# A change to a kernel

A Trainium2 kernel in raw Bass. Each change is traced through the code before it is run; then its result is given, and at the end why.

## The inputs

From the reference program:

~~~python
kernel_name = 'mk_decoder_preln_d1_seqx_r8_e6a80b'
~~~

The reference program's inputs, by name, type and shape:

~~~text
x: float32 [8, 128, 256]
ctx_2048: float32 [8, 128, 256]
L0_attn_wq_codes: float32 [256, 2048]
L0_attn_wq_scales: float32 [8, 2048]
L0_attn_bq: float32 [2048]
L0_attn_wk_codes: float32 [256, 2048]
L0_attn_wk_scales: float32 [8, 2048]
L0_attn_bk: float32 [2048]
L0_attn_wv_codes: float32 [256, 2048]
L0_attn_wv_scales: float32 [8, 2048]
L0_attn_bv: float32 [2048]
L0_attn_wo_codes: float32 [2048, 256]
L0_attn_wo_scales: float32 [64, 256]
L0_attn_bo: float32 [256]
L0_xattn_time_decay: float32 [256]
L0_xattn_time_first: float32 [256]
L0_ffn_W1: float32 [7, 256, 256]
L0_ffn_Wg: float32 [7, 256, 256]
L0_ffn_W2: float32 [7, 256, 256]
L0_ffn_Ws1: float32 [256, 256]
L0_ffn_Wsg: float32 [256, 256]
L0_ffn_Ws2: float32 [256, 256]
L0_ffn_gate_w: float32 [256, 7]
L0_ffn_gate_b: float32 [7]
L0_ffn_biases: float32 [7]
~~~

## The kernel

This version passes the check below. Parts that the changes do not touch are left out, as marked.

~~~python
from contextlib import ExitStack
import concourse.bass as bass
from concourse import mybir
F32 = mybir.dt.float32
F32R = mybir.dt.float32r
ALU = mybir.AluOpType
ACT = mybir.ActivationFunctionType
AX = mybir.AxisListType
P = 128
NB, S, D = 8, 128, 256
HALF = 4
T = HALF * S
NH, DH = 16, 128
KT = D // P
NE, TOPK = 7, 3
EXP = NE + 1
BLK = 32
STEPS = 2 * NH
UNITS = 2 * EXP
PW = KT * 3 * 2 * DH
OW = 2 * D
HW = KT * 2 * D
SEG = S + 1
EPS = 1e-5
EMPTY = -1e38
RESET = -2e38
SCALE = float(DH) ** -0.5
C_BQ, C_BK, C_BV, C_DECAY, C_FIRST, C_GATE = 0, NH, 2 * NH, 3 * NH, 3 * NH + KT, 3 * NH + 2 * KT
C_ALL = C_GATE + KT * NE
R_BO, R_GB, R_BIAS = 0, D, D + NE
R_ALL = D + 2 * NE
PASSES = ((0, 0), (0, 1), (1, 0))
def need(eng, sem, count):
    if not (isinstance(count, int) and count <= 0):
        eng.wait_ge(sem, count)
def live(i, n):
    return not isinstance(i, int) or 0 <= i < n
STAGES = {
    "stats_a": (1, -3), "norm_a": (2, 0), "keys_T": (2, 0), "k_copy": (2, 1),
    "uk_add": (3, 1), "maxima": (5, 2), "decayed": (5, 2), "exponents": (5, 2), "exp_12": (6, 4),
    "exp_34": (7, 4), "values": (7, 4), "scans": (8, 6), "sums": (10, 8), "inverse_1": (11, 8),
    "inverse_2": (13, 9), "outputs_T": (14, 10), "add_y": (15, 11), "norm_b": (16, 13), "x3_T": (16, 13),
    "x3_copies": (17, 14), "gate_logits": (17, 14), "x3_split": (17, 14), "logits": (18, 15),
}
EARLY = ("stats_a", "norm_a", "keys_T", "k_copy")
ATTENTION_AT = {0: (36, 36), 1: (40, 44)}
EXPERTS_AT = {2: (4, 4), 3: (8, 16)}
GATE_PARTS = (2, 7, 6)
GATE_STEPS = sum(GATE_PARTS)
def beside(table, clock, stages, now):
    for pr, starts in table.items():
        for name, stage in stages.items():
            if STAGES[name][clock] + starts[name not in EARLY] == now:
                stage(pr)
def beside_attention(stages, m, s):
    beside(ATTENTION_AT, 0, stages, 2 * m + s)
def beside_experts(stages, u, s):
    beside(EXPERTS_AT, 1, stages, 4 * u + s)
def decoder_layer(nc, x_in, ctx_in, wqkv, sqkv, wo, so, wup, wdown, consts, rows, out):
    with ExitStack() as stack:
        def sb(name, shape, dt=F32):
            return stack.enter_context(nc.sbuf_tensor(name, shape, dt))
        def bank(name):
            return stack.enter_context(nc.psum_tensor(name, [P, 512], F32))
        def sem(name):
            return stack.enter_context(nc.semaphore(name))
        x = sb("x", [P, NB, D])
        ctxT = sb("ctxT", [P, KT, NB * S])
        cst = sb("cst", [P, C_ALL])
        row = sb("row", [P, R_ALL])
        ident = sb("ident", [P, P])
        xnT = [[sb(f"xnT{h}{s}", [P, KT, T], F32R) for s in "hl"] for h in range(2)]
        x3T = [[sb(f"x3T{h}{s}", [P, KT, T], F32R) for s in "hl"] for h in range(2)]
        w_st = [sb(f"w_st{i}", [P, PW]) for i in range(2)]
        s_st = [sb(f"s_st{i}", [P, PW]) for i in range(2)]
        wo_st = [sb(f"wo_st{i}", [P, OW]) for i in range(2)]
        so_st = [sb(f"so_st{i}", [P, OW]) for i in range(2)]
        w_s = [[sb(f"w_s{i}{s}", [P, PW], F32R) for s in "hl"] for i in range(2)]
        wo_s = [[sb(f"wo_s{i}{s}", [P, OW], F32R) for s in "hl"] for i in range(2)]
        q_s = [sb(f"q{s}", [P, T], F32R) for s in "hl"]
# ... lines 81 to 94 left out
        mhalf = sb("mhalf", [P, 2])
        segs = lambda name, n=1: sb(name, [P, n * KT * 2, SEG])
        decay, pp, ap, bp, vp = (segs(n) for n in ("decay", "pp", "ap", "bp", "vp"))
        kp = [segs(f"kp{i}") for i in range(2)]
        dd, ee = segs("dd", 4), segs("ee", 4)
        wneg = sb("wneg", [P, KT])
        uk, tq, num, den = (sb(n, [P, KT * 2, S]) for n in ("uk", "tq", "num", "den"))
# ... lines 102 to 115 left out
        first_in, first_mul, first_hi, first_lo = (
            [sem(f"first_{n}{c}") for c in "qkv"] for n in ("in", "mul", "hi", "lo"))
        cst_in, row_in, ctx_in_s = sem("cst_in"), sem("row_in"), sem("ctx_in")
        w_in = [sem(f"w_in{i}") for i in range(2)]
        wo_in = [sem(f"wo_in{i}") for i in range(2)]
        stored = sem("stored")
        w_mul, w_hi, w_lo, wo_mul, wo_hi, wo_lo = (sem(n) for n in (
            "w_mul", "w_hi", "w_lo", "wo_mul", "wo_hi", "wo_lo"))
        q_psum, k_psum, v_psum, s_psum, t_psum, o_psum, wo_psum = (sem(n) for n in (
            "q_psum", "k_psum", "v_psum", "s_psum", "t_psum", "o_psum", "wo_psum"))
        q_hi, k_hi, q_lo, k_lo, v_cp, e_done, pt_cp, o_hi, o_lo = (sem(n) for n in (
            "q_hi", "k_hi", "q_lo", "k_lo", "v_cp", "e_done", "pt_cp", "o_hi", "o_lo"))
        s_max, n_max, r_inv, p_norm, wo_add = (sem(n) for n in (
            "s_max", "n_max", "r_inv", "p_norm", "wo_add"))
        ln_st, ln_mv, ln_ve, ln_rs, ln_x = ([sem(f"{n}_{a}") for a in "ab"] for n in (
            "ln_st", "ln_mv", "ln_ve", "ln_rs", "ln_x"))
        ln_T = sem("ln_T")
        xn_hi, xn_lo, x_bo = sem("xn_hi"), sem("xn_lo"), sem("x_bo")
        idn, consts_done, pads, wneg_s, dec_s = (sem(n) for n in (
            "idn", "consts_done", "pads", "wneg", "dec"))
        k_cp, uk_cp, p_scan, t_cp, q_max, d12_sub, d34_sub, e12_exp, e34_exp, v_mul, a_scan, b_scan = (sem(n) for n in (
            "k_cp", "uk_cp", "p_scan", "t_cp", "q_max", "d12_sub", "d34_sub", "e12_exp", "e34_exp", "v_mul", "a_scan", "b_scan"))
        n1_s, n2_s, d1_s, num_s, den_s, rec_s, y_s, y_psum, x2_s = (sem(n) for n in (
# ... lines 139 to 144 left out
        def qkv(i, s, kt, mat, a, b):
            at = (mat * KT + kt) * 2 * DH
            return w_s[i][s][:, at + a:at + b]
        def by_block(scales):
            rows_, n = scales.shape
            return scales.rearrange("b (o n) -> b o n", o=1).broadcast_to([rows_, BLK, n])
        def matrix(t, mat):
            return t[:, mat * PW // 3:(mat + 1) * PW // 3]
        def up(i, s, kt, mat, mt):
            at = (kt * 2 + mat) * D + mt * P
            return w_s[i][s][:, at:at + P]
        def seg(t, i=0):
            return t[:, i * 2 * KT:(i + 1) * 2 * KT, 1:SEG]
        def before(t, i=0):
            return t[:, i * 2 * KT:(i + 1) * 2 * KT, 0:S]
        def flat(t, i=0):
            return t[:, i * 2 * KT:(i + 1) * 2 * KT, :].rearrange("p s t -> p (s t)")
        def b_bank(pr):
            return aux if pr < 2 else t_ps
        block = stack.enter_context(nc.Block())
        @block.sync
        def _(sp):
            def load_w(p, i, g):
                need(sp, w_lo, p - 2)
                sp.dma_start(w_st[i][:], wqkv[g]).then_inc(w_in[i], 16)
                sp.dma_start(s_st[i][:], by_block(sqkv[g])).then_inc(w_in[i], 16)
            def load_wo(p, i, g):
                need(sp, wo_lo, p - 1)
                sp.dma_start(wo_st[i][:], wo[g]).then_inc(wo_in[i], 16)
                sp.dma_start(so_st[i][:], by_block(so[g])).then_inc(wo_in[i], 16)
            def load_up(u, i, e):
                need(sp, w_lo, NH + u - 2)
                sp.dma_start(w_st[i][:, 0:HW], wup[e]).then_inc(w_in[i], 16)
            def load_down(u, i, e):
                need(sp, wo_lo, NH + u - 1)
                sp.dma_start(wo_st[i][:], wdown[e]).then_inc(wo_in[i], 16)
            sp.dma_start(x[:, 0:2, :], x_in[:, 0:2, :]).then_inc(x_in_s[0], 16)
            for mat in range(3):
                sp.dma_start(matrix(w_st[0], mat), matrix(wqkv[0], mat)).then_inc(first_in[mat], 16)
            load_wo(0, 0, 0)
            load_w(1, 1, 1)
# ... lines 186 to 188 left out
            for h in range(2):
                def two_pairs(t):
                    for k in range(2):
                        load_w(8 * h + 2 * t + 2 + k, k, 2 * t + 2 + k)
                        load_wo(8 * h + 2 * t + 1 + k, (1 + k) % 2, 2 * t + 1 + k)
# ... lines 194 to 196 left out
                if h == 0:
                    sp.dma_start(ctxT[:], ctx_in).then_inc(ctx_in_s, 16)
                    load_w(8, 0, 0)
                    load_wo(7, 1, 7)
# ... lines 201 to 226 left out
        def _(pool):
            def mul_w(p, i, it):
                need(pool, w_in[i], 32 * (it + i))
                pool.tensor_tensor(w_st[i][:], w_st[i][:], s_st[i][:], ALU.mult).then_inc(w_mul, 1)
            def lo_w(p, i, n=PW):
                need(pool, w_hi, p)
                pool.tensor_tensor(w_s[i][1][:, 0:n], w_st[i][:, 0:n], w_s[i][0][:, 0:n].bitcast(F32),
                                   ALU.subtract).then_inc(w_lo, 1)
            def mul_wo(p, i, it):
                need(pool, wo_in[i], 32 * (it + 1))
                pool.tensor_tensor(wo_st[i][:], wo_st[i][:], so_st[i][:], ALU.mult).then_inc(wo_mul, 1)
            def lo_wo(p, i):
                need(pool, wo_hi, p + 1)
                pool.tensor_tensor(wo_s[i][1][:], wo_st[i][:], wo_s[i][0][:].bitcast(F32),
                                   ALU.subtract).then_inc(wo_lo, 1)
            def rstd_of(a, k):
                need(pool, ln_ve[a], k + 1)
                need(pool, ln_x[a], k)
                pool.tensor_tensor(rstd[a][:], veps[a][:], mhalf[:], ALU.pow).then_inc(ln_rs[a], 1)
            def add_bo(pr, b):
                need(pool, ln_x[0], pr + 1)
                if pr == 0:
                    pool.wait_ge(row_in, 16)
                bo = row[:, R_BO:R_BO + D].rearrange("p (o d) -> p o d", o=1).broadcast_to([P, 2, D])
                pool.tensor_tensor(x[:, b:b + 2, :], x[:, b:b + 2, :], bo, ALU.add).then_inc(x_bo, 1)
            def exponents(pr):
                need(pool, q_max, pr + 1)
                need(pool, t_cp, pr + 1)
                need(pool, e34_exp, pr)
                pool.tensor_tensor(seg(dd, 2), seg(dd, 2), seg(pp), ALU.subtract)
                pool.tensor_tensor(seg(dd, 3), seg(kp[pr % 2]), seg(pp), ALU.subtract).then_inc(d34_sub, 1)
            def values(pr):
                b = 2 * pr
                if pr == 0:
                    pool.wait_ge(ctx_in_s, 16)
                need(pool, e34_exp, pr + 1)
                for ct in range(KT):
                    v = ctxT[:, ct, b * S:(b + 2) * S].rearrange("p (b t) -> p b t", b=2)
                    i = pool.tensor_tensor(vp[:, 2 * ct:2 * ct + 2, 1:SEG],
                                           ee[:, 6 * KT + 2 * ct:6 * KT + 2 * ct + 2, 1:SEG], v, ALU.mult)
                i.then_inc(v_mul, 1)
                need(pool, y_psum, pr)
                for ct in range(KT):
                    v = ctxT[:, ct, b * S:(b + 2) * S].rearrange("p (b t) -> p b t", b=2)
                    i = pool.tensor_tensor(num[:, 2 * ct:2 * ct + 2, :],
                                           ee[:, 2 * KT + 2 * ct:2 * KT + 2 * ct + 2, 1:SEG], v, ALU.mult)
                i.then_inc(n2_s, 1)
                need(pool, a_scan, pr + 1)
                pool.tensor_tensor(uk[:], seg(ee, 0), before(ap), ALU.mult).then_inc(n1_s, 1)
                need(pool, b_scan, pr + 1)
                need(pool, rec_s, 2 * pr)
                pool.tensor_tensor(den[:], seg(ee, 0), before(bp), ALU.mult).then_inc(d1_s, 1)
            def lo_x3(pr):
                h, c = pr // 2, 2 * S * (pr % 2)
                need(pool, x3_hi, pr + 1)
                pool.tensor_tensor(x3T[h][1][:, :, c:c + 2 * S], x3f[:],
                                   x3T[h][0][:, :, c:c + 2 * S].bitcast(F32),
                                   ALU.subtract).then_inc(x3_lo, 1)
            pool.memset(mhalf[:], -0.5).then_inc(idn, 1)
            pool.memset(ident[:], 0.0).then_inc(idn, 1)
            pool.memset(tri[:], 1.0).then_inc(idn, 1)
            pool.wait_ge(idn, 3)
            pool.affine_select(out=ident[:], in_=ident[:], compare_op=ALU.not_equal, fill=1.0, base=0,
                               pattern=[[-1, P]], channel_multiplier=1).then_inc(idn, 1)
            pool.affine_select(out=tri[:], in_=tri[:], compare_op=ALU.is_gt, fill=0.0, base=0,
                               pattern=[[1, NE], [-1, NE]], channel_multiplier=0).then_inc(idn, 1)
            rstd_of(0, 0)
            rstd_of(0, 1)
            pool.wait_ge(first_in[2], 32)
            v0 = matrix(w_st[0], 2)
            pool.tensor_tensor(v0, v0, matrix(s_st[0], 2), ALU.mult).then_inc(first_mul[2], 1)
            pool.wait_ge(first_hi[2], 1)
            pool.tensor_tensor(matrix(w_s[0][1], 2), v0, matrix(w_s[0][0], 2).bitcast(F32),
                               ALU.subtract).then_inc(first_lo[2], 1)
            mul_wo(0, 0, 0)
            mul_w(1, 1, 0)
            def turn(it, sides=None):
                for k in range(2):
                    p = 2 * it + 1 + k
                    lo_w(p, (1 + k) % 2, HW if isinstance(p, int) and p == NH else PW)
                    if sides:
                        sides(4 * it + 2 * k, 0)
                    if live(p + 1, NH):
                        mul_w(p + 1, k % 2, it + 1)
                    if sides:
                        sides(4 * it + 2 * k, 1)
                    lo_wo(p - 1, k)
                    if sides:
                        sides(4 * it + 2 * k + 1, 0)
                    if live(p, NH):
                        mul_wo(p, (1 + k) % 2, it + k)
                    if sides:
                        sides(4 * it + 2 * k + 1, 1)
            def first_norms(m, s):
                if m < 2 and s == 1:
                    add_bo(m, 2 * m)
                elif (m, s) == (1, 0):
                    rstd_of(0, 2)
                elif (m, s) == (2, 1):
                    rstd_of(0, 3)
            def half_1_bias(m, s):
                if m in (NH, NH + 1) and s == 1:
                    add_bo(2 + m - NH, HALF + 2 * (m - NH))
            stages = {
                "stats_a": lambda pr: rstd_of(0, 4 + pr), "exponents": exponents, "values": values,
                "add_y": lambda pr: rstd_of(1, pr), "x3_split": lo_x3,
            }
            turn(0, first_norms)
            with pool.Fori(1, 4) as it:
                turn(it)
            for t in range(4, 8):
                turn(t, lambda m, s: (half_1_bias(m, s), beside_attention(stages, m, s)))
            def unit(u, k, sides=None):
                if live(u + 1, UNITS):
                    lo_w(NH + u + 1, (k + 1) % 2, HW)
                if sides:
                    sides(u, 0)
                lo_wo(NH + u, k)
                if sides:
                    for s in range(1, 4):
                        sides(u, s)
            for u in range(EXP):
                unit(u, u % 2, lambda u, s: beside_experts(stages, u, s))
            unit(8, 0)
            unit(9, 1)
# ... lines 352 to 357 left out
        def _(act):
            def ln1_hi(pr, h, hp_):
                need(act, ln_T, pr + 1)
                act.copy(xnT[h][0][:, :, 2 * S * hp_:2 * S * (hp_ + 1)],
                         aux[:].rearrange("p (k t) -> p k t", k=KT)).then_inc(xn_hi, 1)
            def softmax_exp(n):
                need(act, n_max, n + 1)
                need(act, p_norm, n)
                for b in range(HALF):
                    i = act.activation(e_sb[:, b, :], s_ps[:, b * S:(b + 1) * S], ACT.Exp, bias=nmx[:, b:b + 1],
                                       scale=SCALE, accum_out=rsum[:, b:b + 1])
                i.then_inc(e_done, 1)
            def hi_of(n, ps, dst, bias, ready, done, used):
                need(act, ready, n + 1)
                need(act, used, n)
                act.activation(dst, ps[:], ACT.Identity, bias=bias).then_inc(done, 1)
            def hi_w(p, i, n=PW):
                act.copy(w_s[i][0][:, 0:n], w_st[i][:, 0:n]).then_inc(w_hi, 1)
            def hi_w_start(i):
                act.copy(w_s[i][0][:, 0:PW // 2], w_st[i][:, 0:PW // 2])
            def hi_w_end(i):
                act.copy(w_s[i][0][:, PW // 2:PW], w_st[i][:, PW // 2:PW]).then_inc(w_hi, 1)
            def hi_wo(p, i):
                act.copy(wo_s[i][0][:], wo_st[i][:]).then_inc(wo_hi, 1)
            def k_copy(pr):
                need(act, ln_T, 4 + pr + 1)
                need(act, d34_sub, pr - 1)
                act.copy(seg(kp[pr % 2]), aux[:].rearrange("p (s t) -> p s t", t=S)).then_inc(k_cp, 1)
            def uk_add(pr):
                act.wait_ge(k_cp, pr + 1)
                need(act, num_s, pr)
                for ct in range(KT):
                    i = act.activation(uk[:, 2 * ct:2 * ct + 2, :], kp[pr % 2][:, 2 * ct:2 * ct + 2, 1:SEG],
                                       ACT.Identity, bias=cst[:, C_FIRST + ct:C_FIRST + ct + 1])
                i.then_inc(uk_cp, 1)
            def decayed(pr):
                need(act, p_scan, pr + 1)
                if pr == 0:
                    act.wait_ge(dec_s, 1)
                need(act, e34_exp, pr)
                for ct in range(KT):
                    at = 4 * KT + 2 * ct
                    i = act.activation(dd[:, at:at + 2, 1:SEG], pp[:, 2 * ct:2 * ct + 2, 0:S],
                                       ACT.Identity, bias=wneg[:, ct:ct + 1])
                i.then_inc(t_cp, 1)
            def exp_12(pr):
                need(act, d12_sub, pr + 1)
                need(act, den_s, pr)
                act.activation(ee[:, 0:4 * KT, 1:SEG], dd[:, 0:4 * KT, 1:SEG], ACT.Exp).then_inc(e12_exp, 1)
            def exp_34(pr):
                need(act, d34_sub, pr + 1)
                need(act, b_scan, pr)
                act.activation(ee[:, 4 * KT:, 1:SEG], dd[:, 4 * KT:, 1:SEG], ACT.Exp).then_inc(e34_exp, 1)
            def x3_copies(pr):
                h, c = pr // 2, 2 * S * (pr % 2)
                need(act, x3_psum, pr + 1)
                need(act, x3_lo, pr)
                act.copy(x3f[:], b_bank(pr)[:].rearrange("p (k t) -> p k t", k=KT)).then_inc(x3_cp, 1)
                act.wait_ge(x3_cp, pr + 1)
                act.copy(x3T[h][0][:, :, c:c + 2 * S], x3f[:]).then_inc(x3_hi, 1)
            for mat in range(3):
                act.dma_start(matrix(s_st[0], mat), by_block(matrix(sqkv[0], mat))).then_inc(first_in[mat], 16)
# ... lines 420 to 423 left out
            for mat in range(3):
                act.wait_ge(first_mul[mat], 1)
                act.copy(matrix(w_s[0][0], mat), matrix(w_st[0], mat)).then_inc(first_hi[mat], 1)
                if mat < 2:
                    ln1_hi(mat, 0, mat)
            act.wait_ge(cst_in, 16)
            act.activation(wneg[:], cst[:, C_DECAY:C_DECAY + KT], ACT.Exp).then_inc(wneg_s, 1)
            def step(it, j, half, sides=None):
                m = 4 * it + j
                head = lambda i: i % NH if isinstance(i, int) else i - NH * half
                if live(m - 1, STEPS):
                    softmax_exp(m - 1)
                if live(m - 2, STEPS):
                    n = m - 2
                    hi_of(n, o_ps, o_s[0][:, (j - 2) % 4, :], cst[:, bass.ds(C_BV + head(n), 1)],
                          o_psum, o_hi, o_lo)
                if live(m, STEPS):
                    hi_of(m, q_ps, q_s[0][:], cst[:, bass.ds(C_BQ + head(m), 1)], q_psum, q_hi, q_lo)
                    hi_of(m, k_ps, k_s[0][:], cst[:, bass.ds(C_BK + head(m), 1)], k_psum, k_hi, k_lo)
                    need(act, v_psum, m + 1)
                    b = 2 * (j % 2)
                    act.copy(v_sb[j // 2 % 2][:, b:b + 2, :],
                             v_ps[:].rearrange("p (b f) -> p b f", b=2)).then_inc(v_cp, 1)
                if sides:
                    sides(0)
                if live(m - 1, STEPS):
                    need(act, t_psum, m)
                    act.copy(pT[:], t_ps[:].rearrange("p (b f) -> p b f", b=HALF)).then_inc(pt_cp, 1)
                if live(m, STEPS):
                    if j % 2:
                        p = 2 * it + (j + 3) // 2
                        if live(p, NH):
                            need(act, w_mul, p)
                            hi_w_start((j + 3) // 2 % 2)
                    else:
                        p = 2 * it + j // 2
                        need(act, wo_mul, p + 1)
                        need(act, wo_psum, 2 * p - 2)
                        hi_wo(p, j // 2 % 2)
                        if live(p + 1, NH):
                            if isinstance(m, int) and m == 0:
                                act.wait_ge(w_mul, 1)
                                hi_w_start(1)
                            hi_w_end((j // 2 + 1) % 2)
                if sides:
                    sides(1)
            def turn(it, half, sides=None):
                for j in range(4):
                    step(it, j, half, (lambda s: sides(j, s)) if sides else None)
            def first_norms(j, s):
                if s == 0 and j >= 2:
                    ln1_hi(j, 1, j - 2)
            stages = {"k_copy": k_copy, "uk_add": uk_add, "decayed": decayed, "exp_12": exp_12, "exp_34": exp_34,
                      "x3_copies": x3_copies}
            turn(0, 0, first_norms)
            with act.Fori(1, 4) as it:
                turn(it, 0)
            def loaded(t, i):
                return 32 * (NH // 2 - 1 + i) + 16 * (t + 1)
            for m in range(NH, STEPS + 2):
                if m == STEPS - 2:
                    act.wait_ge(v_psum, STEPS - 2)
                    act.wait_ge(w_in[0], loaded(0, 0))
                    hi_w(NH, 0, HW)
                step(m // 4, m % 4, 1, lambda s: beside_attention(stages, m, s))
                if m == STEPS:
                    act.wait_ge(v_psum, STEPS)
                    act.wait_ge(w_in[1], loaded(0, 1))
                    hi_w(NH + 1, 1, HW)
            def gate_exp(h):
                act.wait_ge(g_step, GATE_STEPS * h + GATE_PARTS[0])
                act.activation(gp[:], g1[:], ACT.Exp).then_inc(g_exp, 1)
            def unit(t, k, sides=None):
                u, n = 2 * t + k, (k + 1) % 2
                if live(u + 1, UNITS) and not (isinstance(u, int) and u == 0):
                    act.wait_ge(w_in[n], loaded(t + k, n))
                    need(act, hg_psum, 2 * u)
                    hi_w(NH + u + 1, n, HW)
                act.wait_ge(wo_in[k], loaded(t, 1))
                if isinstance(u, int) and u < 2:
                    act.wait_ge(wo_psum, STEPS - 2 + 2 * u)
                need(act, y2_psum, 2 * u - 2)
# ... lines 506 to 508 left out
                for mt in range(2):
# ... lines 510 to 512 left out
                    act.activation(th[:, mt, :], h1_ps[mt][:], ACT.Tanh, scale=0.5).then_inc(th_s, 1)
                    if sides and mt == 0:
                        sides(1)
                    need(act, h_s, r + 1)
                    if isinstance(u, int) and u < 2:
                        act.wait_ge(wo_psum, STEPS)
                    act.copy(o_s[0][:, 2 * k + mt, :], hp[:, mt, :]).then_inc(h_hi, 1)
                    if sides:
                        sides(2 + mt)
            def gate_or_beside(u, s):
                if u % EXP == 0 and s == 1:
                    gate_exp(u // EXP)
                if u < EXP:
                    beside_experts(stages, u, s)
            for u in range(EXP + 2):
                unit(u // 2, u % 2, lambda s: gate_or_beside(u, s))
            with act.Fori(5, 7) as t:
                for k in range(2):
# ... lines 531 to 534 left out
        def _(dve):
            sub, mult, add = ALU.subtract, ALU.mult, ALU.add
            def stats(a, k, b):
                need(dve, ln_mv[a], k)
# ... lines 539 to 547 left out
                need(dve, ln_rs[a], k)
                dve.tensor_scalar(veps[a][:], mv[a][:, :, 1], EPS, None, add).then_inc(ln_ve[a], 1)
            def normalised(a, k, b):
                need(dve, ln_rs[a], k + 1)
                need(dve, x3_psum if a else ln_T, k)
                for i in range(2):
                    s = dve.tensor_scalar(lnx[a][:, i, :], x[:, b + i, :], mv[a][:, i, 0:1],
                                          rstd[a][:, i:i + 1], sub, mult)
                s.then_inc(ln_x[a], 1)
            def ln1_lo(pr, h, hp_):
                need(dve, xn_hi, pr + 1)
                c = slice(2 * S * hp_, 2 * S * (hp_ + 1))
                dve.tensor_tensor(xnT[h][1][:, :, c], aux[:].rearrange("p (k t) -> p k t", k=KT),
                                  xnT[h][0][:, :, c].bitcast(F32), sub).then_inc(xn_lo, 1)
            def add_out(w, j, half):
                need(dve, wo_psum, w + 1)
                if isinstance(w, int):
                    half = w // NH
                    if w < 2:
                        dve.wait_ge(x_bo, w + 1)
                    elif NH <= w < NH + 2:
                        dve.wait_ge(x_bo, w - NH + 3)
                need(dve, wo_add, w)
                b = HALF * half + 2 * (j % 2)
                xb = x[:, b:b + 2, :]
                dve.tensor_tensor(xb, w_ps[:].rearrange("p (b d) -> p b d", b=2), xb, add).then_inc(wo_add, 1)
            def softmax_max(n):
                need(dve, s_psum, n + 1)
                need(dve, n_max, n)
                dve.tensor_reduce(mx[:], s_ps[:].rearrange("p (b k) -> p b k", b=HALF), AX.X,
                                  ALU.max).then_inc(s_max, 1)
                dve.wait_ge(s_max, n + 1)
                need(dve, e_done, n)
                dve.tensor_scalar(nmx[:], mx[:], -SCALE, None, mult).then_inc(n_max, 1)
            def softmax_norm(n):
                need(dve, e_done, n + 1)
                need(dve, p_norm, n)
                dve.reciprocal(rinv[:], rsum[:]).then_inc(r_inv, 1)
                dve.wait_ge(r_inv, n + 1)
                need(dve, t_psum, n)
                ri = rinv[:].rearrange("p (b o) -> p b o", o=1).broadcast_to([P, HALF, S])
                dve.tensor_tensor(pn[:], e_sb[:], ri, mult).then_inc(p_norm, 1)
            def lo_of(n, ps, hi, lo, bias, ready, done):
                need(dve, ready, n + 1)
                dve.scalar_tensor_tensor(lo, ps[:], bias, hi.bitcast(F32), add, sub).then_inc(done, 1)
            def maxima(pr):
                need(dve, uk_cp, pr + 1)
                if pr == 0:
                    dve.wait_ge(pads, 1)
                dve.tensor_tensor_scan(flat(pp), flat(decay), flat(kp[pr % 2]), 0.0, add, ALU.max).then_inc(p_scan, 1)
                dve.wait_ge(p_scan, pr + 1)
                need(dve, n1_s, pr)
                dve.tensor_tensor(seg(ap), before(pp), uk[:], ALU.max).then_inc(q_max, 1)
                dve.wait_ge(q_max, pr + 1)
                need(dve, e12_exp, pr)
                dve.tensor_tensor(seg(dd, 0), before(pp), seg(ap), sub)
                dve.tensor_tensor(seg(dd, 1), uk[:], seg(ap), sub).then_inc(d12_sub, 1)
            def scans(pr):
                need(dve, v_mul, pr + 1)
                dve.tensor_tensor_scan(flat(ap), flat(ee, 2), flat(vp), 0.0, mult, add).then_inc(a_scan, 1)
                dve.tensor_tensor_scan(flat(bp), flat(ee, 2), flat(ee, 3), 0.0, mult, add).then_inc(b_scan, 1)
            def sums(pr):
                need(dve, n1_s, pr + 1)
                dve.tensor_tensor(num[:], num[:], uk[:], add).then_inc(num_s, 1)
                need(dve, d1_s, pr + 1)
                dve.tensor_tensor(den[:], den[:], seg(ee, 1), add).then_inc(den_s, 1)
            def inverse_1(pr):
                dve.wait_ge(den_s, pr + 1)
                dve.reciprocal(tq[:, 0:2, :], den[:, 0:2, :]).then_inc(rec_s, 1)
            def inverse_2(pr):
                dve.reciprocal(tq[:, 2:4, :], den[:, 2:4, :]).then_inc(rec_s, 1)
                dve.wait_ge(rec_s, 2 * pr + 2)
                dve.tensor_tensor(num[:], num[:], tq[:], mult).then_inc(y_s, 1)
            def add_y(pr):
                b = 2 * pr
                need(dve, y_psum, pr + 1)
                for i in range(2):
                    s = dve.tensor_tensor(x[:, b + i, :], b_bank(pr)[:, D * i:D * (i + 1)], x[:, b + i, :], add)
                s.then_inc(x2_s, 1)
                dve.wait_ge(x2_s, pr + 1)
                stats(1, pr, b)
            def logits(pr):
                b = 2 * pr
                need(dve, lg_psum, pr + 1)
                for i in range(2):
                    s = dve.tensor_tensor(lg[:, b + i, :], b_bank(pr)[:, NE * i:NE * (i + 1)], row[:, R_GB:R_GB + NE],
                                          add)
                s.then_inc(lg_s, 1)
            def first_mul_of(mat):
                dve.wait_ge(first_in[mat], 32)
                w0 = matrix(w_st[0], mat)
                dve.tensor_tensor(w0, w0, matrix(s_st[0], mat), mult).then_inc(first_mul[mat], 1)
            def first_lo_of(mat):
                dve.wait_ge(first_hi[mat], 1)
                dve.tensor_tensor(matrix(w_s[0][1], mat), matrix(w_st[0], mat),
                                  matrix(w_s[0][0], mat).bitcast(F32), sub).then_inc(first_lo[mat], 1)
            dve.wait_ge(x_in_s[0], 16)
            stats(0, 0, 0)
# ... lines 646 to 655 left out
            def recurrence_constants():
                for t, v in ((kp[0], EMPTY), (kp[1], EMPTY), (vp, 0.0), (ee, 0.0)):
                    dve.memset(t[:, :, 0], v).then_inc(consts_done, 1)
                dve.memset(we[:], 1.0).then_inc(consts_done, 1)
                dve.memset(decay[:], 0.0).then_inc(consts_done, 1)
                dve.wait_ge(wneg_s, 1)
                dve.tensor_scalar(wneg[:], wneg[:], -1.0, None, mult).then_inc(dec_s, 1)
                dve.wait_ge(dec_s, 1)
                dve.wait_ge(consts_done, 6)
                for ct in range(KT):
                    c = decay[:, 2 * ct:2 * ct + 2, 1:SEG]
                    dve.tensor_scalar(c, c, wneg[:, ct:ct + 1], None, add)
                dve.memset(decay[:, :, 0], RESET).then_inc(pads, 1)
            def step(it, j, half, sides=None):
                m = 4 * it + j
                head = lambda i: i % NH if isinstance(i, int) else i - NH * half
                if live(m - 1, STEPS):
                    softmax_max(m - 1)
                if live(m - 4, STEPS):
                    add_out(m - 4, j, half)
                if live(m - 1, STEPS):
                    softmax_norm(m - 1)
                if sides:
                    sides(m, 0)
                if live(m - 2, STEPS):
                    n, i = m - 2, (j - 2) % 4
                    lo_of(n, o_ps, o_s[0][:, i, :], o_s[1][:, i, :], cst[:, bass.ds(C_BV + head(n), 1)],
                          o_hi, o_lo)
                if live(m, STEPS):
                    lo_of(m, q_ps, q_s[0][:], q_s[1][:], cst[:, bass.ds(C_BQ + head(m), 1)], q_hi, q_lo)
                    lo_of(m, k_ps, k_s[0][:], k_s[1][:], cst[:, bass.ds(C_BK + head(m), 1)], k_hi, k_lo)
                if sides:
                    sides(m, 1)
            def first_norms(j, s):
                if (j, s) == (1, 0):
                    dve.wait_ge(x_in_s[2], 16)
                    stats(0, 2, HALF)
                elif s == 0 and j >= 2:
                    normalised(0, j, HALF + 2 * (j - 2))
                elif s == 1 and j >= 2:
                    if j == 2:
                        stats(0, 3, HALF + 2)
                    ln1_lo(j, 1, j - 2)
            def stats_a(pr):
                dve.wait_ge(wo_add, NH * (pr // 2 + 1) - 1 + pr % 2)
                stats(0, 4 + pr, 2 * pr)
            stages = {
                "stats_a": stats_a, "norm_a": lambda pr: normalised(0, 4 + pr, 2 * pr), "maxima": maxima,
                "scans": scans, "sums": sums, "inverse_1": inverse_1, "inverse_2": inverse_2, "add_y": add_y,
                "norm_b": lambda pr: normalised(1, pr, 2 * pr), "logits": logits,
            }
            for j in range(4):
                step(0, j, 0, first_norms)
            with dve.Fori(1, 4) as it:
                for j in range(4):
                    step(it, j, 0)
            for m in range(NH, STEPS + 4):
                step(m // 4, m % 4, 1, lambda m, s: beside_attention(stages, m, s))
                if m == NH:
                    recurrence_constants()
            def gate(h, part):
                c = slice(HALF * h, HALF * (h + 1))
                cast = lambda t: t.rearrange("p (b o) -> p b o", o=1).broadcast_to([P, HALF, NE])
                count = [GATE_STEPS * h + sum(GATE_PARTS[:part])]
                def then(i):
                    count[0] += 1
                    i.then_inc(g_step, 1)
                    dve.wait_ge(g_step, count[0])
                if part == 0:
                    dve.wait_ge(lg_s, 2 * (h + 1))
                    then(dve.tensor_reduce(gs[:], lg[:, c, :], AX.X, ALU.max))
                    then(dve.tensor_tensor(g1[:], lg[:, c, :], cast(gs[:]), sub))
                elif part == 1:
                    dve.wait_ge(g_exp, h + 1)
                    then(dve.tensor_reduce(gs[:], gp[:], AX.X, add))
                    then(dve.reciprocal(gr[:], gs[:]))
                    then(dve.tensor_tensor(g2[:], gp[:], cast(gr[:]), mult))
                    bias = row[:, R_BIAS:R_BIAS + NE].rearrange("p (o e) -> p o e", o=1).broadcast_to([P, HALF, NE])
                    then(dve.tensor_tensor(gb[:], g2[:], bias, add))
# ... lines 735 to 738 left out
                    then(dve.tensor_tensor(r2[:], other, own, ALU.is_equal))
                    then(dve.tensor_tensor(r2[:], r2[:], before_, mult))
                else:
                    then(dve.tensor_tensor(r1[:], r1[:], r2[:], add))
                    then(dve.tensor_reduce(g1[:], r1[:], AX.X, add))
                    then(dve.scalar_tensor_tensor(g1[:], g1[:], float(TOPK), g2[:], ALU.is_lt, mult))
                    then(dve.tensor_reduce(gs[:], g1[:], AX.X, add))
                    then(dve.reciprocal(gr[:], gs[:]))
                    dve.wait_ge(consts_done, 6)
                    then(dve.tensor_tensor(we[:, c, 0:NE], g1[:], cast(gr[:]), mult))
            def add_expert(u, half):
                for bb in range(2):
                    need(dve, y2_psum, 2 * u + bb + 1)
                    need(dve, acc, 2 * u + bb - 1)
                    for i in range(2):
                        b = HALF * half + 2 * bb + i
                        e = u - EXP * half
                        s = dve.scalar_tensor_tensor(x[:, b, :], y_ps[bb][:, D * i:D * (i + 1)],
                                                     we[:, b, bass.ds(e, 1)], x[:, b, :], mult, add)
                    s.then_inc(acc, 1)
            def lo_h(u, k):
                for mt in range(2):
                    need(dve, h_hi, 2 * u + mt + 1)
                    dve.tensor_tensor(o_s[1][:, 2 * k + mt, :], hp[:, mt, :],
                                      o_s[0][:, 2 * k + mt, :].bitcast(F32), sub).then_inc(h_lo, 1)
            def unit(t, k, half, sides=None):
                u = 2 * t + k
                if live(u - 1, UNITS):
                    lo_h(u - 1, (k + 1) % 2)
                if sides:
                    sides(u, 0)
                if live(u - 2, UNITS):
                    add_expert(u - 2, (u - 2) // EXP if isinstance(u, int) else half)
                if sides:
                    sides(u, 1)
                for mt in range(2):
                    r = 2 * u + mt
                    need(dve, th_s, r + 1)
                    dve.scalar_tensor_tensor(th[:, mt, :], th[:, mt, :], 1.0, h1_ps[mt][:], add,
                                             mult).then_inc(a_s, 1)
                    dve.wait_ge(a_s, r + 1)
                    need(dve, hg_psum, r + 1)
                    need(dve, h_lo, r - 1)
                    dve.scalar_tensor_tensor(hp[:, mt, :], th[:, mt, :], 0.5, hg_ps[mt][:], mult,
                                             mult).then_inc(h_s, 1)
                    if sides:
                        sides(u, 2 + mt)
            def gate_or_beside(u, s):
                if u % EXP == 0 and s != 1:
                    gate(u // EXP, (0, None, 1, 2)[s])
                if u < EXP:
                    beside_experts(stages, u, s)
# ... lines 791 to 802 left out
            def split_mm(out_, pairs):
                every = [(l[a], r[b]) for l, r in pairs for a, b in PASSES]
                for i, (l, r) in enumerate(every):
                    mm = pe.matmul(out_, l, r, start=i == 0, stop=i == len(every) - 1)
                return mm
            def ln_transpose(a, k, bank_):
                need(pe, ln_x[a], k + 1)
                for kt in range(KT):
                    for b in range(2):
                        at = (2 * kt + b) * S
                        mm = pe.transpose(bank_[:, at:at + S], lnx[a][:, b, kt * P:(kt + 1) * P], ident[:])
                return mm
            def ln1_T(pr):
                need(pe, xn_lo, pr)
                ln_transpose(0, pr, aux).then_inc(ln_T, 1)
            def scores(n):
                need(pe, q_lo, n + 1)
                need(pe, k_lo, n + 1)
                need(pe, e_done, n)
                for b in range(HALF):
                    c = slice(b * S, (b + 1) * S)
                    mm = split_mm(s_ps[:, c], [([t[:, c] for t in q_s], [t[:, c] for t in k_s])])
                mm.then_inc(s_psum, 1)
            def attend(n, j, vcount):
                need(pe, pt_cp, n + 1)
                need(pe, v_cp, vcount)
                need(pe, o_lo, n)
                i, f = j // 2, (j % 2) * DH
                for b in range(HALF):
                    mm = pe.matmul(o_ps[:, b * S:(b + 1) * S], v_sb[i][:, b, f:f + DH], pT[:, b, :],
                                   start=True, stop=True)
                mm.then_inc(o_psum, 1)
# ... lines 835 to 855 left out
            def prob_T(n):
                need(pe, p_norm, n + 1)
                need(pe, pt_cp, n)
                for b in range(HALF):
                    mm = pe.transpose(t_ps[:, b * S:(b + 1) * S], pn[:, b, :], ident[:])
                mm.then_inc(t_psum, 1)
            def project_out(w, j, pair):
                need(pe, o_lo, 2 * pair + 2)
                need(pe, wo_lo, pair + 1)
                need(pe, wo_add, w)
                i = j // 2
                for b in range(2):
                    t = (2 * (j % 2) + b) * S
                    mm = split_mm(w_ps[:, D * b:D * (b + 1)],
                                  [([o_s[s][:, 2 * i + h, t:t + S] for s in range(2)],
                                    [wo_s[i][s][:, D * h:D * (h + 1)] for s in range(2)]) for h in range(2)])
                mm.then_inc(wo_psum, 1)
            def step(it, j, half, sides=None, filler=None):
                m = 4 * it + j
                if live(m - 1, STEPS):
                    scores(m - 1)
                if filler and not live(m - 1, STEPS):
                    filler()
                if live(m - 2, STEPS):
                    attend(m - 2, (j - 2) % 4, 4 * it + 2 * ((j - 2) // 2) + 2)
                if filler and live(m - 1, STEPS):
                    filler()
                if live(m, STEPS):
                    project(m, j, half, 2 * it + j // 2)
                if sides:
                    sides(m, 0)
                if live(m - 1, STEPS):
                    prob_T(m - 1)
                if live(m - 3, STEPS):
                    project_out(m - 3, (j - 3) % 4, 2 * it + (j - 3) // 2)
                if sides:
                    sides(m, 1)
            def first_norms(j, s):
                if s == 0 and j >= 2:
                    ln1_T(j)
            def keys_T(pr):
                need(pe, xn_lo, 4)
                need(pe, k_cp, pr)
                if pr == 2:
                    pe.wait_ge(lg_s, 2)
                ln_transpose(0, 4 + pr, aux).then_inc(ln_T, 1)
# ... lines 902 to 915 left out
            def x3_T(pr):
                need(pe, x2_s, pr + 1)
                ln_transpose(1, pr, b_bank(pr)).then_inc(x3_psum, 1)
            def gate_logits(pr):
                need(pe, x3_cp, pr + 1)
                for b in range(2):
                    for kt in range(KT):
                        at = C_GATE + NE * kt
                        mm = pe.matmul(b_bank(pr)[:, NE * b:NE * (b + 1)], x3f[:, kt, b * S:(b + 1) * S],
                                       cst[:, at:at + NE], start=kt == 0, stop=kt == KT - 1)
                mm.then_inc(lg_psum, 1)
# ... lines 927 to 936 left out
            def up_projection(u, k, half, mt):
                need(pe, w_lo, NH + u)
                need(pe, x3_lo, 2 * (half + 1))
                xs = x3T[half]
                if isinstance(u, int) and u == 0:
                    for used in ((q_lo, k_lo), (v_cp, e_done))[mt]:
                        pe.wait_ge(used, STEPS)
                need(pe, h_s, 2 * u + mt - 1)
                for mat, ps, ready in ((0, h1_ps, h1_psum), (1, hg_ps, hg_psum)):
                    split_mm(ps[mt][:], [([up(k, s, kt, mat, mt) for s in range(2)],
                                          [xs[s][:, kt, :] for s in range(2)])
                                         for kt in range(KT)]).then_inc(ready, 1)
# ... lines 949 to 984 left out
def kernel(**inputs):
# ... lines 986 to 991 left out
    def by_pair(mats, rows, tiles):
        t = np.stack(mats).reshape(len(mats), tiles, rows, pairs, 2 * DH)
        return np.ascontiguousarray(t.transpose(3, 2, 0, 1, 4)).reshape(pairs, rows, -1)
    def over_block(s):
        return s
# ... lines 997 to 1017 left out
    t = {k: nc.dram_tensor(k, v.shape, mb.dt.from_np(v.dtype), kind="ExternalInput").ap()
         for k, v in arrays.items()}
    out = nc.dram_tensor("out", (S, NB, D), mb.dt.from_np(arrays["x_in"].dtype), kind="ExternalOutput").ap()
# ... lines 1021 to 1025 left out
~~~

## The check

Each version is built for the chip and then run in the instruction-level simulator with its race detector on. The run must end, and the outputs must be finite and agree with the reference within bounds. A version can fail by a data race, a semaphore race, a deadlock, NaN or inf, wrong values, a read of memory that it has not written, or a refusal by the build. The simulator fills memory that was never written with NaN and refuses most reads of bytes that still belong to an earlier tile.

## Change 1, to the kernel above

~~~diff
--- before.py
+++ after.py
@@ -38,7 +38,8 @@
 STAGES = {
     "stats_a": (1, -3), "norm_a": (2, 0), "keys_T": (2, 0), "k_copy": (2, 1),
     "uk_add": (3, 1), "maxima": (5, 2), "decayed": (5, 2), "exponents": (5, 2), "exp_12": (6, 4),
-    "exp_34": (7, 4), "values": (7, 4), "scans": (8, 6), "sums": (10, 8), "inverse_1": (11, 8),
+    "exp_34": (7, 4), "value_products": (7, 4), "scans": (9, 6), "state_products": (9, 6), "sums": (10, 8),
+    "inverse_1": (11, 8),
     "inverse_2": (13, 9), "outputs_T": (14, 10), "add_y": (15, 11), "norm_b": (16, 13), "x3_T": (16, 13),
     "x3_copies": (17, 14), "gate_logits": (17, 14), "x3_split": (17, 14), "logits": (18, 15),
 }
@@ -255,22 +256,18 @@
                 need(pool, e34_exp, pr)
                 pool.tensor_tensor(seg(dd, 2), seg(dd, 2), seg(pp), ALU.subtract)
                 pool.tensor_tensor(seg(dd, 3), seg(kp[pr % 2]), seg(pp), ALU.subtract).then_inc(d34_sub, 1)
-            def values(pr):
+            def value_products(pr):
                 b = 2 * pr
                 if pr == 0:
                     pool.wait_ge(ctx_in_s, 16)
-                need(pool, e34_exp, pr + 1)
-                for ct in range(KT):
-                    v = ctxT[:, ct, b * S:(b + 2) * S].rearrange("p (b t) -> p b t", b=2)
-                    i = pool.tensor_tensor(vp[:, 2 * ct:2 * ct + 2, 1:SEG],
-                                           ee[:, 6 * KT + 2 * ct:6 * KT + 2 * ct + 2, 1:SEG], v, ALU.mult)
-                i.then_inc(v_mul, 1)
+                need(pool, e12_exp, pr + 1)
                 need(pool, y_psum, pr)
                 for ct in range(KT):
                     v = ctxT[:, ct, b * S:(b + 2) * S].rearrange("p (b t) -> p b t", b=2)
                     i = pool.tensor_tensor(num[:, 2 * ct:2 * ct + 2, :],
                                            ee[:, 2 * KT + 2 * ct:2 * KT + 2 * ct + 2, 1:SEG], v, ALU.mult)
                 i.then_inc(n2_s, 1)
+            def state_products(pr):
                 need(pool, a_scan, pr + 1)
                 pool.tensor_tensor(uk[:], seg(ee, 0), before(ap), ALU.mult).then_inc(n1_s, 1)
                 need(pool, b_scan, pr + 1)
@@ -300,35 +297,40 @@
                                ALU.subtract).then_inc(first_lo[2], 1)
             mul_wo(0, 0, 0)
             mul_w(1, 1, 0)
+            def wo_splits(p, k, it):
+                lo_wo(p - 1, k)
+                if live(p, NH):
+                    mul_wo(p, (1 + k) % 2, it + k)
             def turn(it, sides=None):
                 for k in range(2):
                     p = 2 * it + 1 + k
                     lo_w(p, (1 + k) % 2, HW if isinstance(p, int) and p == NH else PW)
+                    wo_first = not (isinstance(p, int) and p == 1)
+                    if wo_first:
+                        wo_splits(p, k, it)
                     if sides:
                         sides(4 * it + 2 * k, 0)
+                        sides(4 * it + 2 * k, 1)
                     if live(p + 1, NH):
                         mul_w(p + 1, k % 2, it + 1)
-                    if sides:
-                        sides(4 * it + 2 * k, 1)
-                    lo_wo(p - 1, k)
+                    if not wo_first:
+                        wo_splits(p, k, it)
                     if sides:
                         sides(4 * it + 2 * k + 1, 0)
-                    if live(p, NH):
-                        mul_wo(p, (1 + k) % 2, it + k)
-                    if sides:
                         sides(4 * it + 2 * k + 1, 1)
             def first_norms(m, s):
-                if m < 2 and s == 1:
-                    add_bo(m, 2 * m)
-                elif (m, s) == (1, 0):
+                if (m, s) == (1, 0):
                     rstd_of(0, 2)
                 elif (m, s) == (2, 1):
                     rstd_of(0, 3)
+                elif s == 1 and m % 2:
+                    add_bo(m // 2, 2 * (m // 2))
             def half_1_bias(m, s):
                 if m in (NH, NH + 1) and s == 1:
                     add_bo(2 + m - NH, HALF + 2 * (m - NH))
             stages = {
-                "stats_a": lambda pr: rstd_of(0, 4 + pr), "exponents": exponents, "values": values,
+                "stats_a": lambda pr: rstd_of(0, 4 + pr), "exponents": exponents, "value_products": value_products,
+                "state_products": state_products,
                 "add_y": lambda pr: rstd_of(1, pr), "x3_split": lo_x3,
             }
             turn(0, first_norms)
@@ -373,10 +375,6 @@
                 act.activation(dst, ps[:], ACT.Identity, bias=bias).then_inc(done, 1)
             def hi_w(p, i, n=PW):
                 act.copy(w_s[i][0][:, 0:n], w_st[i][:, 0:n]).then_inc(w_hi, 1)
-            def hi_w_start(i):
-                act.copy(w_s[i][0][:, 0:PW // 2], w_st[i][:, 0:PW // 2])
-            def hi_w_end(i):
-                act.copy(w_s[i][0][:, PW // 2:PW], w_st[i][:, PW // 2:PW]).then_inc(w_hi, 1)
             def hi_wo(p, i):
                 act.copy(wo_s[i][0][:], wo_st[i][:]).then_inc(wo_hi, 1)
             def k_copy(pr):
@@ -454,17 +452,15 @@
                         p = 2 * it + (j + 3) // 2
                         if live(p, NH):
                             need(act, w_mul, p)
-                            hi_w_start((j + 3) // 2 % 2)
+                            hi_w(p, (j + 3) // 2 % 2)
                     else:
                         p = 2 * it + j // 2
                         need(act, wo_mul, p + 1)
                         need(act, wo_psum, 2 * p - 2)
                         hi_wo(p, j // 2 % 2)
-                        if live(p + 1, NH):
-                            if isinstance(m, int) and m == 0:
-                                act.wait_ge(w_mul, 1)
-                                hi_w_start(1)
-                            hi_w_end((j // 2 + 1) % 2)
+                        if isinstance(m, int) and m == 0:
+                            act.wait_ge(w_mul, 1)
+                            hi_w(1, 1)
                 if sides:
                     sides(1)
             def turn(it, half, sides=None):
@@ -603,11 +599,20 @@
                 dve.tensor_tensor(seg(dd, 0), before(pp), seg(ap), sub)
                 dve.tensor_tensor(seg(dd, 1), uk[:], seg(ap), sub).then_inc(d12_sub, 1)
             def scans(pr):
+                if pr == 0:
+                    dve.wait_ge(ctx_in_s, 16)
+                need(dve, e34_exp, pr + 1)
+                for ct in range(KT):
+                    v = ctxT[:, ct, 2 * pr * S:2 * (pr + 1) * S].rearrange("p (b t) -> p b t", b=2)
+                    i = dve.tensor_tensor(vp[:, 2 * ct:2 * ct + 2, 1:SEG],
+                                          ee[:, 6 * KT + 2 * ct:6 * KT + 2 * ct + 2, 1:SEG], v, mult)
+                i.then_inc(v_mul, 1)
                 need(dve, v_mul, pr + 1)
                 dve.tensor_tensor_scan(flat(ap), flat(ee, 2), flat(vp), 0.0, mult, add).then_inc(a_scan, 1)
                 dve.tensor_tensor_scan(flat(bp), flat(ee, 2), flat(ee, 3), 0.0, mult, add).then_inc(b_scan, 1)
             def sums(pr):
                 need(dve, n1_s, pr + 1)
+                need(dve, n2_s, pr + 1)
                 dve.tensor_tensor(num[:], num[:], uk[:], add).then_inc(num_s, 1)
                 need(dve, d1_s, pr + 1)
                 dve.tensor_tensor(den[:], den[:], seg(ee, 1), add).then_inc(den_s, 1)
~~~

### Trace

1. The hunks in diff order.
- `STAGES`: `values` at (7, 4) splits into `value_products` (7, 4) and `state_products` (9, 6); `scans` moves from (8, 6) to (9, 6).
- Pool: the `vp` products are removed, the `num` product waits on `e12_exp`, and `uk`/`den` products get their own stage.
- Pool `turn`: `lo_wo` and `mul_wo` move ahead of `sides` and `mul_w`, except at p == 1. Both even-m sides run before `mul_w`.
- `first_norms` on Pool: `add_bo` moves to (1,1) and (3,1).
- ACT: the half copies become one `hi_w`; `w_hi` is incremented a step earlier.
- DVE `scans`: it makes the `vp` products after `ctx_in_s` and `e34_exp`. `sums` also waits on `n2_s`.

2. ACT `hi_w`: does the full copy overwrite weights that PE still reads? At j = 1 of turn 0, p = 2, and w_s[0][0] held pair 0. The same step has already waited for q_psum, k_psum and v_psum >= 2, covering both projections of pair 0. At m = 3, p = 3, all three are >= 4. A middle trip, it = 2, j = 1: p = 6, slot 0, psum counts >= 10, so pair 4 is finished. At m = 29, p = 16 is not live. `need(act, v_psum, m + 1)` together with the two `hi_of` waits closes it. `project` is left out, but those counters are all three of its outputs.

3. Count of `w_hi`: p = 1 at m = 0, then p = 2..15 once each, giving 15; `hi_w(NH, 0, HW)` gives 16. `lo_w(p)` waits for p, so lo_w(16) matches. `w_mul` is p after mul_w(p), which is what ACT waits for. At m = 0 the source is guarded by `act.wait_ge(w_mul, 1)`. DMA reuse: load_w(p+2) waits w_lo >= p, which follows w_hi >= p, so no copy still reads `w_st`.

4. Pool turn 0: is there a cycle?
- p = 1: lo_w(1) needs w_hi 1, from ACT m = 0 after mul_wo(0) and mul_w(1), both issued earlier. mul_w(2) needs w_in[0] >= 32, lo_wo(0) needs wo_hi 1, and mul_wo(1) needs wo_in[1] >= 32. Side (1,0), rstd_of(0,2), needs ln_ve 3 from DVE step 1.
- p = 2: lo_w(2) needs w_hi 2 from ACT step 1, whose w_mul 2 exists. lo_wo(1) needs wo_hi 2 from ACT step 2. That step needs pair 1 projected (w_lo 1, done) and ln_T 3, through DVE `normalised` and ln_rs 3, produced at (1,0) before this wait. mul_wo(2) needs wo_in[0] >= 64; its load waits wo_lo 1, and the load_w(3) ahead of it waits w_lo 1, both met.
- rstd_of(0,3) at (2,1) precedes mul_w(3). DVE step 3 needs ln_rs 4 and ACT step 3 needs w_mul 3. Neither is needed earlier by Pool, so this chain is acyclic.

5. Fori trip it = 2: lo_w(5) needs w_hi 5 (ACT step 7, w_mul 5 from the previous turn). lo_wo(4) needs wo_hi 5 from ACT step 8, with wo_mul 5 and wo_psum 6. PE step 8 reaches project_out(5) with wo_lo 3. mul_wo(5) and mul_w(6) follow, then the same for k = 1. `hi_wo` overwrites slot 0 only after wo_psum covers w = 5.

6. Last turns: lo_wo now waits for ACT step m (m even) through its `sides(0)` before Pool's sides of m. Could something there need Pool's side of m? Pool stages have attention clocks 1, 5, 7, 9, 15, 17 from bases 36, 40 or 44. None falls at (even m, 0), and (even m, 1) cannot be awaited by ACT's (m, 0). PE x3_T(1) at now = 60 needs ln_x[1], which needs rstd at 59, side (29,1), already issued. At it = 7, k = 1, lo_w(16) needs w_hi 16 before ACT step 30, and lo_wo(15) needs wo_hi 16 in step 30; both are reachable.

7. Does mul_w after side (m,1) starve ACT step m + 1? Exponents(0) at 41, side (20,1), wait q_max and t_cp. ACT `decayed(0)` is also at (20,1), before step 21 waits for w_mul. state_products(0) at 45, side (22,1), waits on DVE scans(0) at 45, which needs e34_exp from 43. No wait points forward.

8. `add_bo`: x_bo reaches 1 at (1,1) and 2 at (3,1); DVE asks for 1 at step 4 and 2 at step 5. Both fall in turn 0, and `ln_x[0]` >= pr + 1 guards the x read by `normalised`. `m // 2` gives pr 0, b 0 and pr 1, b 2, as previously.

9. DVE `vp` products: who writes the inputs? ee slot 3 starts at 6*KT and comes from `exp_34`, covered by e34_exp >= pr + 1. ctxT comes from a DMA, covered by `dve.wait_ge(ctx_in_s, 16)`. Shapes are [128, 2, 128] on each operand, all in SBUF from partition 0, so the different-quadrant hazard in the Trainium skill's VectorE page does not arise. The skill says DRAIN does not make a same-engine read-after-write safe; the `v_mul` wait before the scan does. The overwrite of vp against scan pr - 1 is ordered by e34_exp, which itself needed b_scan >= pr.

10. Removed Pool waits: does the `num` product race without e34_exp? It reads ee slot 1, inside the 0:4*KT written by `exp_12`, hence e12_exp suffices. Overwriting `num` waits y_psum >= pr. The next exp_12 waits den_s, which follows the new n2_s wait. `sums` reads num after n1_s and n2_s.

11. `uk` and `den` in state_products: DVE's last read of uk precedes a_scan, on which Pool waits. uk_add(pr+1) waits num_s. den waits rec_s >= 2*pr. ap is rewritten by maxima(pr+1) only after n1_s >= pr+1. bp is rewritten by the next scan after sums waited on d1_s.

12. Timing of pair 1: value_products at 51 needs y_psum 1 from outputs_T(0) at 50 (body left out, timing unchanged). scans and state_products are at 53; state_products comes after x3_split(0) on Pool, which needs ACT x3_copies(0) at 53. sums at 54 follows logits(0), whose PE producer is at 53. uk_add(1) at 47 needs num_s 1 from 46. No cycle.

13. Expert phase: pr 2 has exp_34 and value_products at 8, scans and state_products at 10, sums at 12; pr 3 has them at 20, 22, 24. DVE at (2,2) waits on ACT side (2,0), issued before ACT waits for that unit's h_s. y_psum 3 comes from 14, before 20. The old Pool body waited at 8 for a scan at 10; now it waits less.

14. Names: `values`, `hi_w_start` and `hi_w_end` have no remaining printed user, and every new stage name has a `STAGES` key. Left-out lines near ACT's start cannot be checked for the removed helpers.

15. No fault was found. The riskiest new access is the full `hi_w` into w_s at odd steps, closed by `need(act, v_psum, m + 1)` with the q and k waits. Next is Pool's earlier `lo_wo` wait, closed by the stage clocks. The forecast is a pass, with residual risk in the long wait chains and unseen bodies.

Verdict before the run: it passes the check (chance of passing: 87 in 100).

### Result

The version failed with a data race.

~~~text
RaceCondition: Single-core race (core 0)
READ(x) without proper synchronization with prior op WRITE(x) which is Pool instruction #28, but this READ is only synchronized with Pool instructions through #27.
Prior Instruction I-382 :  PL TensorTensor wait:S[ln_x_a]>=2 out=[dt.float32@x_set+512:[[2048, 128], [1, 512]]] in=[dt.float32@x_set+512:[[2048, 128], [1, 512]], dt.float32@row_set:[[270, 128], [0, 2], [1, 256]]] op=AluOpType.add  update:S[x_bo]++1
Current Instruction I-1809 : DVE TensorTensor wait:S[wo_add]>=R[DVE_tmp_1762] out=[dt.float32@x_set+512:[[2048, 128], [1, 512]]] in=[dt.float32@w_ps_set:[[512, 128], [1, 512]], dt.float32@x_set+512:[[2048, 128], [1, 512]]] op=AluOpType.add  update:S[wo_add]++1
~~~

## Trying a fix

The message names two adds on `x[:, 2:4, :]` (offset 512): the write is Pool's `add_bo(1, 2)`, instruction #28, which raises `x_bo`; the read is DVE's `add_out`, whose printed wait is on `wo_add` by a register. That register places it in `dve.Fori(1, 4)`: w = m - 4 = 1 falls at it = 1, j = 1. There w is no int, so the printed `x_bo` wait for w < 2 is never built; turn 0 has m - 4 < 0. Step 8 counted on that wait. Before the change `add_bo(1)` stood at (1, 1), ahead of `rstd_of(0, 3)`, whose `ln_rs` DVE awaits. The line `elif s == 1 and m % 2` moved it to (3, 1), behind that and `mul_w(3)`. DVE must await `x_bo` 2 before the loop; this keeps the new placement and covers w = 0 too. The half 1 waits have integer w and are built.

~~~diff
--- before.py
+++ after.py
@@ -712,4 +712,5 @@
             for j in range(4):
                 step(0, j, 0, first_norms)
+            dve.wait_ge(x_bo, 2)
             with dve.Fori(1, 4) as it:
                 for j in range(4):
~~~

Pool raises `x_bo` twice in turn 0, so the count of 2 is reached and covers both biases before any `add_out`. The new risk is a cycle: Pool reaches (3, 1) after `lo_wo(1)`, which needs ACT step 2, and after `mul_w(3)`, which needs a load freed by `w_lo` 1. Neither needs DVE beyond step 3, so the wait ends. The remaining risk is a later fault in the moved recurrence stages that this race hid. Chance of passing: 88 in 100.

The patched version passed the check.

The run confirms that the wait cures the race and adds no deadlock; the patched version was not run on a chip. `add_bo` keeps its new place. What it gives up is overlap: the DVE work of step 4 ahead of `add_out`, such as `softmax_max(3)`, now also waits for `add_bo(1)`. The `w < 2` branch in `add_out` stays as dead code and could be removed, since it misleads a reader.

## Why change 1 failed

A wait placed under a Python type test is part of the program only where that test holds while the kernel is built. In `add_out` the test fails for each looped w of the first half, so the order of the bias adds has to come from elsewhere.

Before the change it came from Pool's queue order and DVE step 3, which waits in `normalised` through `need(dve, ln_rs[a], k + 1)`, value 4.

On the chip the result can be wrong. By the Trainium skill's overview, engines synchronize only through semaphores, and both instructions read, add and write the same x, so one addition can be lost.

The trace in hindsight. Step 8 went wrong: "DVE asks for 1 at step 4 and 2 at step 5." It read `dve.wait_ge(x_bo, w + 1)` as emitted, without checking the type of w.

The printed driver shows otherwise: `for j in range(4): step(0, j, 0, first_norms)` is the only unrolled part of steps 0 to 15 on DVE, and `step(it, j, 0)` makes m = 4 * it + j symbolic. The remaining question was then what else put DVE behind `add_bo(1)`. The other guard in step 8, `ln_x[0]`, protects the read by `normalised`, not `add_out`.

`add_bo(0)` at (1, 1) still precedes `rstd_of(0, 3)` at (2, 1), so only the second pair is exposed. Step 4's account of Pool turn 0 holds, and it is also why the wait in the patched version can end.

To carry over. When a change moves a producer later on its queue, check that each consumer wait is really emitted: a wait under `isinstance(w, int)` vanishes inside `Fori`, and the old order may have rested on another instruction's semaphore.
